# A change to a kernel

A Trainium2 kernel in raw Bass. Each change is traced through the code before it is run; then its result is given, and at the end why.

## The inputs

From the reference program:

~~~python
kernel_name = 'mk_dlrm_tower_d1_rec_r8_01dc1e'
~~~

The reference program's inputs, by name, type and shape:

~~~text
dense_ctx: float32 [1024, 16]
ids: int32 [1024, 32]
tbl_0: float32 [125000, 16]
tbl_1: float32 [1250, 16]
tbl_2: float32 [1000, 16]
tbl_3: float32 [125000, 16]
tbl_4: float32 [125000, 16]
tbl_5: float32 [1250, 16]
tbl_6: float32 [12500, 16]
tbl_7: float32 [1250, 16]
tbl_8: float32 [1000, 16]
tbl_9: float32 [1000, 16]
tbl_10: float32 [1250, 16]
tbl_11: float32 [125000, 16]
tbl_12: float32 [1250, 16]
tbl_13: float32 [12500, 16]
tbl_14: float32 [1250, 16]
tbl_15: float32 [1250, 16]
tbl_16: float32 [1000, 16]
tbl_17: float32 [1000, 16]
tbl_18: float32 [12500, 16]
tbl_19: float32 [125000, 16]
tbl_20: float32 [125000, 16]
tbl_21: float32 [1250, 16]
tbl_22: float32 [125000, 16]
tbl_23: float32 [125000, 16]
tbl_24: float32 [12500, 16]
tbl_25: float32 [125000, 16]
tbl_26: float32 [125000, 16]
tbl_27: float32 [125000, 16]
tbl_28: float32 [12500, 16]
tbl_29: float32 [125000, 16]
tbl_30: float32 [12500, 16]
tbl_31: float32 [1000, 16]
W_top1: float32 [272, 512]
b_top1: float32 [512]
W_top2: float32 [512, 256]
b_top2: float32 [256]
W_top3: float32 [256, 1]
L0_rec_W0: float32 [128, 1024]
L0_rec_b0: float32 [128]
L0_rec_W1: float32 [128, 2048]
L0_rec_b1: float32 [128]
L0_rec_W2: float32 [128, 2048]
L0_rec_b2: float32 [128]
~~~

## The kernel

This version passes the check below. Parts that the changes do not touch are left out, as marked.

~~~python
from contextlib import ExitStack
import concourse.bass as bass
from concourse import mybir
ALU = mybir.AluOpType
AXIS = mybir.AxisListType
ACT = mybir.ActivationFunctionType
F32 = mybir.dt.float32
F32R = mybir.dt.float32r
I32 = mybir.dt.int32
U32 = mybir.dt.uint32
P = 128
FIELDS = 32
EMBED = 16
HALF = 64
QUAD = 4
COLS = QUAD * P
TILES_PER_BLOCK = EMBED // QUAD
ITEM = 2
GROUP = 4
CHUNKS = FIELDS * HALF // P
GROUPS = CHUNKS // GROUP
ITEMS = CHUNKS // ITEM
XROWS = FIELDS + FIELDS // 2
# ... lines 24 to 26 left out
RUN = 8
WRAP = FIELDS - 2
BYTES = 4
TOP1, TOP2 = 512, 256
def number(t):
    return TILES_PER_BLOCK * t[0] + t[1]
def after(t, n):
    return (t[0], t[1] + n)
def uses_of_parity(t):
# ... lines 36 to 62 stand in the diff
def units_to(unit, layers=(1, 2, 3)):
# ... lines 64 to 74 stand in the diff
        self.steady = [len(of_kind(SLOT, kind)) for kind in (WHOLE, *SPLIT)]
        assert all(TILES_PER_BLOCK * n % ring == 0 for n, ring in zip(self.steady, RING))
    def items(self, s):
# ... lines 78 to 89 stand in the diff
            return self.before(kind, number(s)) + self.rank(s, item)
        return TILES_PER_BLOCK * self.steady[kind] * s[0] + self.before(kind, s[1]) + self.rank(s, item)
    def place(self, s, item, ring):
        kind = self.kind(s, item)
        if isinstance(s[0], int):
            return self.entry(s, item) % ring[kind]
        return (self.before(kind, s[1]) + self.rank(s, item)) % ring[kind]
def dlrm_tower(nc, dense_ctx, ids, tables, w_top1, b_top1, w_top2, b_top2, w_top3,
               w0, b0, w1, b1, w2, b2, xcols, out):
    batch = ids.shape[0]
    BLOCKS = batch // P
    TILES = BLOCKS * TILES_PER_BLOCK
    assert len(tables) == FIELDS
    plan = Plan(TILES)
    LAST0, LAST1, LAST2 = (0, GROUP // ITEM - 1), (1, ITEMS - 1), (2, ITEMS - 1)
    with ExitStack() as ctx:
        def sb(name, shape, dt=F32):
            return ctx.enter_context(nc.sbuf_tensor(name, shape, dt))
        def sb_at(name, shape, dt=F32):
            size = BYTES
            for n in shape[1:]:
                size *= n
            tensor = sb(name, shape, dt)
            return tensor, nc.sbuf_base - size
        def over(name, shape, dt, address):
            return nc.alloc_sbuf_tensor_at(name, shape, dt, offset=address)
        def ps(name, shape):
            return ctx.enter_context(nc.psum_tensor(name, shape, F32))
        def sem(name):
            return ctx.enter_context(nc.semaphore(name))
# ... lines 120 to 125 stand in the diff
        dense_parts = sb("dense_parts", [P, batch], F32R)
        wt_dense_parts = sb("wt_dense_parts", [P, TOP1], F32R)
        ident = sb("ident", [P, P])
        bias0 = sb("bias0", [P, 1])
        bias1 = sb("bias1", [P, 1])
        bias_kept = sb("bias_kept", [P, 1])
        bias_last = sb("bias_last", [P, 1])
        neg_last = sb("neg_last", [P, 1])
        last_tiles = sb("last_tiles", [P, 1])
        bt1 = sb("bt1", [P, TOP1 // P])
        bt2 = sb("bt2", [P, TOP2 // P])
        ids_sb = sb("ids_sb", [P, BLOCKS, FIELDS], I32)
        ids_now = sb("ids_now", [P, FIELDS], I32)
# ... lines 139 to 150 stand in the diff
                         for kind in SPLIT]
        unsplit, low = [None], [None]
        for kind in SPLIT:
            unsplit.append([])
            low.append([])
            for r in range(RING[kind]):
                raw, raw_at = sb_at(f"unsplit{kind}{r}", [P, ITEM, COLS])
                unsplit[kind].append(raw)
                low[kind].append(over(f"low{kind}{r}", [P, ITEM, COLS], F32R, raw_at))
        kept = [sb(f"kept{p}", [P, COLS]) for p in range(KEPT)]
        acc_kept = sb("acc_kept", [P, COLS])
        acc_last = sb("acc_last", [P, COLS])
# ... lines 163 to 169 stand in the diff
        wt1_low = over("wt1_low", WT, F32R, shifted_at)
        wt1_high = over("wt1_high", WT, F32R, shifted_at + 2 * TOP1 * BYTES)
        wt2 = over("wt2", WT, F32, emb_at)
        wt2_low = over("wt2_low", WT, F32R, emb_at)
        wt2_high = over("wt2_high", WT, F32R, four_times_at)
        hidden1 = over("hidden1", [P, 2 * TOP1 // P, TOP1], F32, spread_at[0])
        hidden1_low = over("hidden1_low", [P, 2 * TOP1 // P, TOP1], F32R, spread_at[0])
        hidden1_high = over("hidden1_high", [P, 2 * TOP1 // P, TOP1], F32R, spread_at[0] + 2 * TOP1 // P * TOP1 * BYTES)
        y0 = ps("y0", [P, COLS])
        y1 = ps("y1", [P, COLS])
        y2 = [ps(f"y2_{p}", [P, COLS]) for p in range(2)]
        h0 = ps("h0", [P, COLS])
        part = ps("part", [P, COLS])
        h1 = ps("h1", [P, COLS])
        xT = ps("xT", [P, COLS])
# ... lines 185 to 189 left out
        s_ordered = sem("s_ordered")
        s_dense = sem("s_dense")
        s_biases = sem("s_biases")
        s_wt1 = sem("s_wt1")
# ... lines 194 to 206 stand in the diff
        s_dense_high = sem("s_dense_high")
        s_dense_parts = sem("s_dense_parts")
        s_now = sem("s_now")
        s_block = sem("s_block")
# ... lines 211 to 215 left out
        s_xcols = sem("s_xcols")
# ... lines 217 to 219 left out
        s_first_rows = sem("s_first_rows")
# ... lines 221 to 223 left out
        s_made = [sem(f"s_made{kind}") for kind in (WHOLE, *SPLIT)]
        s_high = [None] + [sem(f"s_high{kind}") for kind in SPLIT]
        s_low = [None] + [sem(f"s_low{kind}") for kind in SPLIT]
# ... lines 227 to 229 left out
        s_used = [sem(f"s_used{kind}") for kind in (WHOLE, *SPLIT)]
        s_tail = sem("s_tail")
        s_tail_high = sem("s_tail_high")
        s_tail_low = sem("s_tail_low")
        s_tail_used = sem("s_tail_used")
# ... lines 235 to 241 left out
        s_top_high = sem("s_top_high")
        s_top_low = sem("s_top_low")
# ... lines 244 to 250 left out
        w2_raw = flat(spread[0][:, 6:12, :])
        w0_raw = flat(spread[0][:, 12:14, :])
        w0_wide = flat(spread[1][:, 9:13, :])
        w0_dist = flat(spread[0][:, 14:16, :])
        w_turned = [flat(prod[r][:, :, :]) for r in range(4)]
        dense_wide = flat(spread[1][:, 0:2, :]).rearrange("p (n c) -> p n c", c=P)
        wt_dense = spread[1][:, 2, :]
# ... lines 258 to 264 stand in the diff
                     (1, 1, 0): y1, (1, 1, 1): h0, (1, 1, 2): part, (1, 1, 3): h1,
                     (2, 0, 0): xT, (2, 0, 1): y0, (2, 1, 0): xT, (2, 1, 1): y0,
                     (3, 0, 0): y2[0], (3, 1, 0): y2[1]}
        PREP_GROUPS = 2 + 2 * GROUPS
        block = ctx.enter_context(nc.Block())
        @block.sync
        def _(sp):
# ... lines 272 to 274 left out
            for to, of in ((slice(0, ALL), slice(0, ALL)), (slice(ALL, ALL + MORE), slice(0, MORE))):
                sp.dma_start(w1_raw[0:HALF, to], w1[HALF:P, of]).then_inc(s_w1, 16)
                sp.dma_start(w1_raw[HALF:P, to], w1[0:HALF, of]).then_inc(s_w1, 16)
            for to, of in ((slice(0, ALL), slice(0, ALL)), (slice(ALL, ALL + MORE), slice(0, MORE))):
                sp.dma_start(w2_raw[:, to], w2[:, of]).then_inc(s_w2, 16)
            for to, of in ((bias0[HALF:P, :], b0[HALF:P]), (bias1[0:HALF, :], b1[HALF:P]),
                           (bias_kept[0:HALF, :], b0[0:HALF]), (bias_kept[HALF:P, :], b1[0:HALF]),
                           (bias_last[:, :], b2)):
                sp.dma_start(to, of.rearrange("(p a) -> p a", a=1)).then_inc(s_biases, 16)
            def store_x(t):
                sp.wait_ge(s_xrows, number(t) + 1)
                sp.dma_start(xcols[number(t)], xrows[:, :]).then_inc(s_xcols, 16)
            def load_shifted(t):
                x = xcols[number(t)]
                sp.wait_ge(s_xcols, 16 * (number(t) + 1))
# ... lines 290 to 294 left out
                for j in range(GROUP):
                    sp.dma_start(shifted_tail[FIELDS * j:FIELDS * (j + 1), :],
                                 x[FIELDS // 2:XROWS, :]).then_inc(s_shifted_tail, 16)
            def load_spread(t, g):
                x = xcols[number(t)]
                k = t[1]
                if not (isinstance(t[0], int) and number(t) < 2):
                    item = (2, GROUP // ITEM * (g + 1) - 1)
                    sp.wait_ge(s_made[plan.kind(after(t, -1), item)], plan.entry(after(t, -1), item) + 1)
# ... lines 304 to 323 left out
            sp.wait_ge(s_xcols, 16)
# ... lines 325 to 329 left out
            sp.wait_ge(s_first, 2 * len(FIRST_ORDER))
            sp.wait_ge(s_xcols, 16 * 2)
# ... lines 332 to 344 left out
            sp.wait_ge(s_made[WHOLE], plan.entry((BLOCKS - 1, TILES_PER_BLOCK - 2), LAST0) + 1)
            sp.dma_start(wt1[:, :].rearrange("p (c n) -> p c n", n=TOP1),
                         w_top1[0:2 * P, :].rearrange("(c p) n -> p c n", p=P)).then_inc(s_wt1, 16)
            sp.wait_ge(s_four, TILES)
            sp.dma_start(wt2[:, :].rearrange("p (c n) -> p c n", n=TOP2),
                         w_top2.rearrange("(c p) n -> p c n", p=P)).then_inc(s_wt2, 16)
            for n in range(2):
                sp.wait_ge(s_row, n + 1)
                sp.dma_start(out.rearrange("b a -> a b")[:, TOP1 * n:TOP1 * (n + 1)],
                             y_rows[n][0:1, :]).then_inc(s_out, 16)
            sp.wait_ge(s_out, 32)
        @block.gpsimd
        def _(pool):
            pool.memset(ident[:, :], 0.0).then_inc(s_ones, 1)
# ... lines 359 to 365 stand in the diff
                pool.wait_ge(s_now, b + 1)
                pool.sem_inc(s_block, 1)
            def begin(b):
                pool.wait_ge(s_looked, 16 * FIELDS * b)
                pool.wait_ge(s_emb, b)
                next_ids(b)
            def look_up(f):
                pool.indirect_dma_start(
                    out=looked_up[:, f, :], out_offset=None, in_=tables[f][:, :],
                    in_offset=bass.IndirectOffsetOnAxis(ap=ids_now[:, f:f + 1].bitcast(U32), axis=0),
                ).then_inc(s_looked, 16)
            def split_low(s, item):
                e, kind = plan.entry(s, item), BY_POOL
                pool.wait_ge(s_high[kind], e + 1)
# ... lines 380 to 396 stand in the diff
                            look_up(FIELDS // TILES_PER_BLOCK * quarter + left.pop(0))
# ... lines 398 to 405 stand in the diff
                for f in left:
                    look_up(FIELDS // TILES_PER_BLOCK * quarter + f)
            next_ids(0)
# ... lines 409 to 421 stand in the diff
            with pool.Fori(0, BLOCKS - 2) as i:
                for k in range(START, START + TILES_PER_BLOCK):
                    slot((i, k))
            for k in range(START, 2 * TILES_PER_BLOCK + 1):
                slot((BLOCKS - 2, k))
        @block.tensor
        def _(pe):
            def turn(n, chunks, rows, source):
                if n >= 2:
                    pe.wait_ge(s_stored, n - 1)
                for c in range(chunks):
                    last = pe.transpose(prep[n % 2][0:rows, c, :], source(c), ident[:, :])
                last.then_inc(s_turned, 1)
            def turn_dense():
                pe.wait_ge(s_dense, 16 * 2 * P // COPY)
                for b in range(BLOCKS):
                    last = pe.transpose((y0, y1)[b // GROUP][:, P * (b % GROUP):P * (b % GROUP + 1)], dense_wide[:, b, :],
                                        ident[:, :])
                last.then_inc(s_denseT, 1)
# ... lines 441 to 456 left out
            def turn_x(t):
                pe.wait_ge(s_four, number(t) + 1)
                if not (isinstance(t[0], int) and number(t) == 0):
                    pe.wait_ge(s_xrows, number(t))
                    pe.wait_ge(s_made[WHOLE], plan.entry(after(t, -2), LAST0) + 1)
                for e in range(QUAD):
                    last = pe.transpose(xT[:, P * e:P * (e + 1)],
                                        four_times[:, e, :, :].rearrange("p a f -> p (a f)"), ident[:, :])
                last.then_inc(s_xT, 1)
            def accumulator(s, layer):
                return y2[(s[1] - 1) % 2] if layer == 2 else (y0, y1)[layer]
# ... lines 468 to 474 left out
            def multiply(s, item):
                layer, n = item
# ... lines 477 to 480 left out
                if kind == WHOLE:
                    z = prod[plan.place(s, item, RING)]
                    pe.wait_ge(s_made[kind], e + 1)
                    for c in range(ITEM):
                        w = (w0T, w1T)[layer][:, ITEM * n + c, :]
                        last = pe.matmul(y[:, :], w, z[:, c, :], start=(n == 0 and c == 0),
                                         stop=(item in (LAST0, LAST1) and c == ITEM - 1))
                    last.then_inc(s_used[kind], 1)
                else:
# ... lines 490 to 497 stand in the diff
                if item == TAIL:
                    pe.wait_ge(s_tail_low, number(s) + 2)
                    pe.matmul(y0[:, :], w0T_tail[:, :], tail_parts[:, :], start=False, stop=False).then_inc(s_tail_used, 1)
                    return
                kind = plan.kind(s, item)
# ... lines 503 to 510 stand in the diff
                nxt = after(s, 2)
                turn_after = (2, 4) if (2, 4) in items else TURN_AFTER.get(number(s))
                waiting = None
                for item in items:
                    if item != TAIL:
# ... lines 516 to 518 left out
                    waiting = item if item == TAIL or plan.kind(s, item) != WHOLE else None
                    if item in between:
                        first_unit(between[item])
                    if item == turn_after and (not isinstance(s[0], int) or number(nxt) < TILES):
                        if waiting and item == items[-1]:
# ... lines 524 to 530 left out
            def turn_rotated(t, n, c):
                pe.wait_ge(s_rotated, len(FIRST_ORDER) * t + n + 1)
                for e in range(QUAD):
                    last = pe.transpose(first_shifted[t][c][:, P * e:P * (e + 1)], rotated[t][c][:, P * e:P * (e + 1)],
                                        ident[:, :])
                last.then_inc(s_first, 1)
            for n, c in enumerate(FIRST_ORDER):
# ... lines 538 to 544 stand in the diff
            with pe.Fori(0, BLOCKS - 1) as i:
                for k in range(START, START + TILES_PER_BLOCK):
                    slot((i, k))
            def three_passes(y, w_high, w_low, z_high, z_low, start=False, stop=False):
                pe.matmul(y, w_high, z_high, start=start, stop=False)
                pe.matmul(y, w_low, z_high, start=False, stop=False)
# ... lines 551 to 561 left out
            def top2(unit):
                _, n, m = unit
                pe.wait_ge(s_hidden_low, TOP1 // P * (n + 1))
# ... lines 565 to 567 left out
                for c in range(TOP1 // P):
                    cols = slice(TOP2 * c + P * m, TOP2 * c + P * (m + 1))
                    of = TOP1 // P * n + c
                    last = three_passes(unit_bank[unit][:, :], wt2_high[:, cols], wt2_low[:, cols],
                                        hidden1_high[:, of, :], hidden1_low[:, of, :],
                                        start=(c == 0), stop=(c == TOP1 // P - 1))
                last.then_inc(s_top, 1)
            def top3(unit):
                _, n, _ = unit
                pe.wait_ge(s_relu, units_to((2, n, 1), (1, 2)))
                pe.wait_ge(s_sum2, TILES - 1 + n + 1)
                for c in range(TOP2 // P):
                    last = pe.matmul(unit_bank[unit][0:1, :], wt3[:, c:c + 1], prod[2 * n + c][:, 0, :],
                                     start=(c == 0), stop=(c == TOP2 // P - 1))
                last.then_inc(s_top, 1)
            def first_unit(unit):
                if unit == (1, 0, 0):
                    pe.wait_ge(s_top_high, 3)
                    pe.wait_ge(s_top_low, 3)
                    pe.wait_ge(s_kept1, TILES)
# ... lines 588 to 594 left out
            pe.wait_ge(s_made[plan.kind((BLOCKS - 1, TILES_PER_BLOCK), LAST2)],
# ... lines 596 to 608 left out
            top2((2, 0, 1))
            top2((2, 1, 0))
            top3((3, 0, 0))
            top2((2, 1, 1))
            top3((3, 1, 0))
        @block.scalar
        def _(act):
            TOP_HIGH_AFTER = {(TILES - 1, (2, 2)): (0, 1), (TILES - 1, (2, 3)): (2,), (TILES - 1, (2, 4)): (3,),
                              (TILES, (2, 4)): (4,)}
            RELU_AFTER = {(TILES, (2, 3)): (1, 0, 0), (TILES, (2, 5)): (1, 0, 1), (TILES, (2, 7)): (1, 0, 2)}
            for r, (raw, s_w, landed) in enumerate(((w1_raw, s_w1, 64), (w1_raw, s_w1, 64), (w2_raw, s_w2, 32), (w2_raw, s_w2, 32))):
                act.wait_ge(s_w, landed)
                for half in range(2):
                    first = (2 * GROUP * (r % 2) + CHUNKS * half) * HALF
                    last = act.copy(w_turned[r].rearrange("p (c h i j) -> p h c i j", h=2, i=HALF // RUN, j=RUN)[:, half],
                                    bass.AP(raw.tensor, raw.offset + first,
# ... lines 625 to 631 stand in the diff
            act.wait_ge(s_dense, 16 * 2 * P // COPY)
            act.copy(wt_dense_parts[:, :], wt_dense).then_inc(s_dense_high, 1)
            def take_rows(t):
                b = t[0] + t[1] // TILES_PER_BLOCK
                act.wait_ge(s_looked, 16 * FIELDS * (b + 1))
                act.copy(emb[:, :, :], looked_up[:, :, :]).then_inc(s_emb, 1)
            def repeat_fields(t):
                q = t[1] % TILES_PER_BLOCK
                act.wait_ge(s_emb, t[0] + t[1] // TILES_PER_BLOCK + 1)
                act.wait_ge(s_xT, number(t))
                act.copy(four_times[:, :, :, :],
                         emb[:, :, QUAD * q:QUAD * (q + 1)].rearrange("p f e -> p e f").unsqueeze(2).to_broadcast(
                             [P, QUAD, GROUP, FIELDS])).then_inc(s_four, 1)
            def take_x(t):
                act.wait_ge(s_xT, number(t) + 1)
                act.wait_ge(s_xcols, 16 * number(t))
                act.copy(xrows[:, :], xT[0:XROWS, :]).then_inc(s_xrows, 1)
            def go_on(h, y, half, bias, s_h):
                lanes = slice(half * HALF, half * HALF + HALF)
                for to in (slice(0, HALF), slice(HALF, P)):
                    last = act.activation(h[to, :], y[lanes, :], ACT.Relu, bias=bias[lanes, :])
                last.then_inc(s_h, 1)
            def keep(t, y, half, s_kept):
                lanes = slice(half * HALF, half * HALF + HALF)
                act.activation(kept[t[1] % KEPT][lanes, :], y[lanes, :], ACT.Relu,
                               bias=bias_kept[lanes, :]).then_inc(s_kept, 1)
            def split_high(s, item):
                e, kind = plan.entry(s, item), plan.kind(s, item)
# ... lines 660 to 670 stand in the diff
                    act.wait_ge(s_made[WHOLE], plan.entry(s, LAST1) + 1)
                go_on(h0, y0, 1, bias0, s_h0)
                if not isinstance(s[0], int) or number(s) >= 2:
                    act.wait_ge(s_sum_kept, number(s) - 1)
                keep(after(s, 1), y0, 0, s_kept0)
            def slot(s):
                items = plan.items(s)
                nxt = after(s, 2)
                more = not isinstance(s[0], int) or number(nxt) < TILES
# ... lines 680 to 697 stand in the diff
                            top_high(part)
                    if isinstance(s[0], int) and (number(s), item) in RELU_AFTER:
                        if item == (2, 3):
                            act.wait_ge(s_top_b, 3 * 16)
# ... lines 702 to 714 left out
                if more and x_after is None and LAST1 not in items:
                    take_x(nxt)
                if LAST1 in items:
                    act.wait_ge(s_used[WHOLE], plan.entry(s, LAST1) + 1)
                    if LAST2 in items:
                        act.wait_ge(s_made[plan.kind(s, LAST2)], plan.entry(s, LAST2) + 1)
                    go_on(h1, y1, 0, bias1, s_h1)
# ... lines 722 to 727 stand in the diff
                    copy = act.copy(z_high[0][col][:, :], (z_kept, z_last)[col][:, 0:TOP1])
                elif part == 2:
                    act.wait_ge(s_wt1, 16)
                    copy = act.copy(wt1_high[:, :], wt1[:, :])
                elif part == 3:
                    act.wait_ge(s_wt2, 16)
                    act.wait_ge(s_xT, TILES)
                    act.wait_ge(s_xcols, 16 * TILES)
                    copy = act.copy(wt2_high[:, :], wt2[:, :])
                else:
                    act.wait_ge(s_z, 2 * BLOCKS + col)
                    copy = act.copy(z_high[1][col][:, :], (z_kept, z_last)[col][:, TOP1:2 * TOP1])
                copy.then_inc(s_top_high, 1)
            def relu(unit):
                layer, n, m = unit
                act.wait_ge(s_top, units_to(unit))
                bank = unit_bank[unit][:, :]
                if layer == 1:
                    of = TOP1 // P * n + m
                    act.activation(hidden1[:, of, :], bank, ACT.Relu, bias=bt1[:, m:m + 1])
                    act.activation(hidden1_high[:, of, :], bank, ACT.Relu, bias=bt1[:, m:m + 1]).then_inc(s_relu, 1)
# ... lines 749 to 753 left out
            def take_first(t):
                for n, c in enumerate(FIRST_ORDER):
                    act.wait_ge(s_first, len(FIRST_ORDER) * t + n + 1)
                    act.copy(shifted_tail[:, :] if c == GROUP else shifted[:, c, :], first_shifted[t][c][:, :]).then_inc(
# ... lines 758 to 760 left out
            act.wait_ge(s_tail, 1)
            act.wait_ge(s_made[WHOLE], GROUP // ITEM)
# ... lines 763 to 776 left out
        def _(dve):
# ... lines 778 to 789 left out
            for a in range(GROUP):
                dve.tensor_copy(w0_dist[:, P * a:P * (a + 1)].rearrange("p (j f) -> p j f", f=FIELDS),
                                bass.AP(w0_wide.tensor, w0_wide.offset + a,
                                        [list(w0_wide.ap[0]), [GROUP, GROUP], [2 * FIELDS + 1, FIELDS]])).then_inc(s_sym, 1)
# ... lines 794 to 801 left out
            dve.tensor_copy(w0_dist[:, FIELDS * (H + 1):FIELDS * (H + GROUP)].rearrange("p (a f) -> p a f", f=FIELDS),
                            once.unsqueeze(1).to_broadcast([P, GROUP - 1, FIELDS])).then_inc(s_sym, 1)
# ... lines 804 to 807 left out
            def dense_low():
# ... lines 809 to 814 left out
                dve.tensor_tensor(wt_dense_parts[HALF:P, :], wt_dense[HALF:P, :], wt_dense_parts[HALF:P, :].bitcast(F32),
                                  ALU.subtract).then_inc(s_dense_parts, 1)
            for n, home in enumerate(homes):
# ... lines 818 to 820 left out
                source = prep[1][:, 0, :] if n == 1 else prep[n % 2]
                if n == 1:
                    dve.tensor_copy(home, source).then_inc(s_tail_w, 1)
                    dve.wait_ge(s_tail_w, 1)
                    for quarter in (1, 3):
                        lanes = slice(FIELDS * quarter, FIELDS * (quarter + 1))
                        last = dve.tensor_tensor(w0T_tail[lanes, :], source[lanes, :],
                                                 w0T_tail[lanes, :].bitcast(F32), ALU.subtract)
                    last.then_inc(s_stored, 1)
                elif n in lows:
                    dve.tensor_copy(home, source).then_inc(s_w_high, 1)
# ... lines 832 to 837 stand in the diff
            dve.tensor_scalar(last_tiles[:, :], bias_last[:, :], float(TILES_PER_BLOCK), None, ALU.mult).then_inc(s_neg, 1)
            dve.wait_ge(s_neg, 2)
            dve.wait_ge(s_stored, PREP_GROUPS)
            dve.sem_inc(s_sum2, 1)
            dve.sem_inc(s_z, 1)
            def rotate(t):
                unwrapped_rows = unwrapped[t].rearrange("p (e w) -> p e w", w=XROWS)
# ... lines 845 to 848 left out
                for c in FIRST_ORDER:
                    dve.tensor_copy(rotated[t][c].rearrange("p (e a f) -> p e a f", a=GROUP, f=FIELDS),
                                    bass.AP(unwrapped[t].tensor, unwrapped[t].offset + (c if c < GROUP else FIELDS // 2),
                                            [list(unwrapped[t].ap[0]), [XROWS, QUAD],
                                             [GROUP if c < GROUP else 0, GROUP], [1, FIELDS]])).then_inc(s_rotated, 1)
            def multiply(s, item):
                layer, n = item
                t = after(s, {0: 1, 1: 0, 2: -1}[layer])
                if isinstance(s[0], int) and number(s) < 1 and layer == 0:
                    dve.wait_ge(s_first_rows, len(FIRST_ORDER) * number(t) + {TAIL: 1, (0, 0): 3, (0, 1): 5}[item])
                elif item == (0, 0):
                    dve.wait_ge(s_shifted, 16 * GROUP * (number(t) - 1))
                if item == (0, 0):
                    dve.wait_ge(s_xT, number(t) + 1)
# ... lines 863 to 870 stand in the diff
                if layer == 1:
                    if n == 0:
                        dve.wait_ge(s_h0, number(t) + 1)
                    if n % (GROUP // ITEM) == 0:
                        dve.wait_ge(s_spread[t[1] % 2][n // (GROUP // ITEM)], 16 * uses_of_parity(t))
                if item == (2, 0):
                    dve.wait_ge(s_h1, number(t) + 1)
                e, kind = plan.entry(s, item), plan.kind(s, item)
                if not isinstance(e, int) or e >= RING[kind]:
                    dve.wait_ge(s_used[kind], e - RING[kind] + 1)
                r = plan.place(s, item, RING)
# ... lines 882 to 901 stand in the diff
                e, kind = plan.entry(s, item), BY_DVE
                dve.wait_ge(s_high[kind], e + 1)
                r = plan.place(s, item, RING)
                dve.tensor_tensor(low[kind][r][:, :, :], unsplit[kind][r][:, :, :],
                                  high[kind][r][:, :, :].bitcast(F32), ALU.subtract).then_inc(s_low[kind], 1)
            def first_of_block(t, col):
                if t[1] % TILES_PER_BLOCK:
# ... lines 909 to 922 left out
            def add_last(t):
                dve.wait_ge(s_used[plan.kind(after(t, 1), LAST2)], plan.entry(after(t, 1), LAST2) + 1)
# ... lines 925 to 947 left out
            def top_low(part):
                dve.wait_ge(s_top_high, part + 1)
                n, col = part // 4, part % 2
                if part in (2, 3):
                    low, raw, high = ((wt1_low, wt1, wt1_high), (wt2_low, wt2, wt2_high))[part - 2]
                    dve.tensor_tensor(low[:, :], raw[:, :], high[:, :].bitcast(F32), ALU.subtract).then_inc(s_top_low, 1)
                else:
                    rows = slice(TOP1 * n, TOP1 * (n + 1))
                    dve.tensor_tensor(z_low[col][:, rows], (z_kept, z_last)[col][:, rows],
                                      z_high[n][col][:, :].bitcast(F32), ALU.subtract).then_inc(s_top_low, 1)
            def hidden_low(unit):
                _, n, m = unit
                dve.wait_ge(s_relu, units_to(unit, (1, 2)))
                of = TOP1 // P * n + m
                dve.tensor_tensor(hidden1_low[:, of, :], hidden1[:, of, :], hidden1_high[:, of, :].bitcast(F32),
                                  ALU.subtract).then_inc(s_hidden_low, 1)
# ... lines 964 to 983 stand in the diff
                    if s[1] >= START and item == ADD_KEPT_AFTER:
                        add_kept(after(s, -2))
                    if s[1] >= START and item == FOLD_KEPT_AFTER:
                        fold_kept(after(s, -2))
                    if plan.is_last(s) and item == (2, 0):
                        add_kept(after(s, -2))
# ... lines 990 to 996 stand in the diff
                            top_low(part)
                    if isinstance(s[0], int) and (number(s), item) in HIDDEN_AFTER:
                        hidden_low(HIDDEN_AFTER[number(s), item])
                    if item == (2, 4) and s[1] >= START:
                        fold_last(after(s, -2))
# ... lines 1002 to 1024 left out
def kernel(**inputs):
# ... lines 1026 to 1035 left out
    tiles = batch // P * TILES_PER_BLOCK
# ... lines 1037 to 1044 left out
~~~

## The check

Each version is built for the chip and then run in the instruction-level simulator with its race detector on. The run must end, and the outputs must be finite and agree with the reference within bounds. A version can fail by a data race, a semaphore race, a deadlock, NaN or inf, wrong values, a read of memory that it has not written, or a refusal by the build. The simulator fills memory that was never written with NaN and refuses most reads of bytes that still belong to an earlier tile.

## Change 1, to the kernel above

~~~diff
--- before.py
+++ after.py
@@ -36,27 +36,33 @@
     return TILES_PER_BLOCK // 2 * t[0] + t[1] // 2 + 1
 TAIL = (0, -1)
 SLOT = [(1, 0), (1, 1), (2, 0), (1, 2), (2, 1), (1, 3), (0, 0), (2, 2), TAIL, (1, 4), (0, 1),
-        (2, 3), (1, 5), (2, 4), (1, 6), (2, 5), (1, 7), (2, 6), (2, 7)]
-MADE = SLOT[:-4] + [(2, 6), (2, 5), (1, 7), (2, 7)]
+        (1, 5), (2, 4), (2, 3), (1, 6), (2, 5), (1, 7), (2, 6), (2, 7)]
+MAKE_A, LOW_A, MAKE_B, LOW_B = range(4)
+TAIL_LOW = TAIL + (LOW_A,)
+MADE = [(1, 0), (1, 1), (2, 0), (1, 2), (2, 1), (1, 3), (0, 0), (2, 2), TAIL, (1, 4), (0, 1), TAIL_LOW,
+        (2, 3, MAKE_A), (1, 5), (2, 3, LOW_A), (2, 4), (2, 3, MAKE_B), (1, 6), (2, 3, LOW_B), (2, 6, MAKE_A), (2, 5),
+        (2, 6, LOW_A), (1, 7), (2, 6, MAKE_B), (2, 7), (2, 6, LOW_B)]
 EARLY = {-1: [TAIL, (0, 0), (0, 1)],
          0: [(1, 0), (1, 1), (0, 0), (1, 2), TAIL, (1, 3), (0, 1), (1, 4), (1, 5), (1, 6), (1, 7)]}
+EARLY_MADE = {-1: [TAIL, (0, 0), TAIL_LOW, (0, 1)],
+              0: [(1, 0), (1, 1), (0, 0), (1, 2), TAIL, (1, 3), TAIL_LOW, (0, 1), (1, 4), (1, 5), (1, 6), (1, 7)]}
 TURN_AFTER = {-1: (0, 1), 0: (1, 4)}
 START = 2
 WHOLE, BY_POOL, BY_DVE = range(3)
 SPLIT = (BY_POOL, BY_DVE)
 RING = (4, 4, 2)
-IN_PARTS = (2, 6)
+IN_PARTS = [(2, 3), (2, 6)]
+SPLIT1 = (1, 5)
 LAST_BY_DVE = [(2, 2), (2, 5), (2, 7)]
 ADD_KEPT_AFTER = (1, 1)
 KEPT = 4
 FOLD_KEPT_AFTER = (2, 2)
 LOOKUPS_AFTER = ((0, 0, 2, 0, 0, 3, 3), (0, 0, 1, 1, 1, 2, 2))
 LOOKUPS_FIRST = (0, 1)
-LOOKUPS_BEFORE_TAIL = 4
-def kind_of(item, last):
+def kind_of(item, last, early=False):
     if item[0] < 2:
-        return WHOLE
-    return BY_DVE if item in (LAST_BY_DVE if last else [IN_PARTS]) else BY_POOL
+        return BY_POOL if item == SPLIT1 and not early else WHOLE
+    return BY_DVE if item in (LAST_BY_DVE if last else IN_PARTS) else BY_POOL
 FIRST_UNITS = {(2, 1): (1, 0, 0), (2, 3): (1, 0, 1), (2, 5): (1, 0, 2), (2, 7): (1, 0, 3)}
 UNITS = [(1, 0, 0), (1, 0, 1), (1, 0, 2), (1, 0, 3), (2, 0, 0), (1, 1, 0), (1, 1, 1), (1, 1, 2), (1, 1, 3),
          (2, 0, 1), (2, 1, 0), (3, 0, 0), (2, 1, 1), (3, 1, 0)]
@@ -64,11 +70,11 @@
     return len([u for u in UNITS[:UNITS.index(unit) + 1] if u[0] in layers])
 def slot_items(n, tiles):
     tile = {0: n + 1, 1: n, 2: n - 1}
+    if n == tiles:
+        return [(2, m) for m in range(ITEMS)]
     return [x for x in EARLY.get(n, SLOT) if 0 <= tile[x[0]] < tiles]
-def made_items(items):
-    return [x for x in MADE if x in items] if IN_PARTS in items and (1, 7) in items else items
-def of_kind(items, kind, last=False):
-    return [x for x in items if x != TAIL and kind_of(x, last) == kind]
+def of_kind(items, kind, last=False, early=False):
+    return [x for x in items if x != TAIL and kind_of(x, last, early) == kind]
 class Plan:
     def __init__(self, tiles):
         self.tiles = tiles
@@ -78,12 +84,21 @@
         return slot_items(number(s), self.tiles) if isinstance(s[0], int) else SLOT
     def is_last(self, s):
         return isinstance(s[0], int) and number(s) == self.tiles
+    def is_early(self, s):
+        return isinstance(s[0], int) and number(s) < 1
+    def steps(self, s):
+        if self.is_last(s):
+            return self.items(s)
+        made = EARLY_MADE[number(s)] if self.is_early(s) else MADE
+        return [x for x in made if x[:2] in self.items(s)]
+    def in_parts(self, s, item):
+        return item in IN_PARTS and not self.is_last(s)
     def kind(self, s, item):
-        return kind_of(item, self.is_last(s))
+        return kind_of(item, self.is_last(s), self.is_early(s))
     def before(self, kind, n):
-        return sum(len(of_kind(slot_items(m, self.tiles), kind)) for m in range(-1, n))
+        return sum(len(of_kind(slot_items(m, self.tiles), kind, False, m < 1)) for m in range(-1, n))
     def rank(self, s, item):
-        return of_kind(self.items(s), self.kind(s, item), self.is_last(s)).index(item)
+        return of_kind(self.items(s), self.kind(s, item), self.is_last(s), self.is_early(s)).index(item)
     def entry(self, s, item):
         kind = self.kind(s, item)
         if isinstance(s[0], int):
@@ -120,6 +135,8 @@
         w0T = sb("w0T", [P, GROUP, P])
         w0T_tail = sb("w0T_tail", [P, P], F32R)
         w1T = sb("w1T", [P, CHUNKS, P])
+        w1T_high = sb("w1T_high", [P, ITEM, P], F32R)
+        w1T_low = sb("w1T_low", [P, ITEM, P], F32R)
         w2T_high = sb("w2T_high", [P, CHUNKS, P], F32R)
         w2T_low = sb("w2T_low", [P, CHUNKS, P], F32R)
         wt3 = sb("wt3", [P, TOP2 // P])
@@ -139,12 +156,11 @@
         emb, emb_at = sb_at("emb", [P, FIELDS, EMBED])
         looked_up = sb("looked_up", [P, FIELDS, EMBED])
         four_times, four_times_at = sb_at("four_times", [P, QUAD, GROUP, FIELDS])
-        xrows = sb("xrows", [XROWS, COLS])
+        xrows, xrows_at = sb_at("xrows", [XROWS, COLS])
         shifted, shifted_at = sb_at("shifted", [P, GROUP, COLS])
         shifted_tail, shifted_tail_at = sb_at("shifted_tail", [P, COLS])
         spread, spread_at = zip(*[sb_at(f"spread{p}", [P, CHUNKS, COLS]) for p in range(2)])
         prod = [sb(f"prod{r}", [P, ITEM, COLS]) for r in range(RING[WHOLE])]
-        tail, tail_at = sb_at("tail", [P, COLS])
         tail_high, tail_high_at = sb_at("tail_high", [P, COLS], F32R)
         tail_parts, tail_parts_at = sb_at("tail_parts", [P, COLS], F32R)
         high = [None] + [[sb(f"high{kind}{r}", [P, ITEM, COLS], F32R) for r in range(RING[kind])]
@@ -163,7 +179,7 @@
         z_kept, z_kept_at = sb_at("z_kept", [P, batch])
         z_last, z_last_at = sb_at("z_last", [P, batch])
         z_low = [over("z_kept_low", [P, batch], F32R, z_kept_at), over("z_last_low", [P, batch], F32R, z_last_at)]
-        z_high = [[over("z_high00", [P, TOP1], F32R, tail_at), over("z_high01", [P, TOP1], F32R, tail_high_at)],
+        z_high = [[over("z_high00", [P, TOP1], F32R, xrows_at), over("z_high01", [P, TOP1], F32R, tail_high_at)],
                   [over("z_high10", [P, TOP1], F32R, tail_parts_at), over("z_high11", [P, TOP1], F32R, shifted_tail_at)]]
         WT = [P, 2 * TOP1]
         wt1 = over("wt1", WT, F32, shifted_at)
@@ -194,13 +210,13 @@
         s_wt2 = sem("s_wt2")
         s_top_b = sem("s_top_b")
         s_ones = sem("s_ones")
-        s_zero = sem("s_zero")
         s_ident = sem("s_ident")
         s_neg = sem("s_neg")
         s_sym = sem("s_sym")
         s_turned = sem("s_turned")
         s_stored = sem("s_stored")
         s_w_high = sem("s_w_high")
+        s_w1_high = sem("s_w1_high")
         s_tail_w = sem("s_tail_w")
         s_clear = sem("s_clear")
         s_denseT = sem("s_denseT")
@@ -258,7 +274,7 @@
         FIRST_AT = (3, 9)
         unwrapped = [flat(spread[1][:, n:n + 1, :])[:, 0:QUAD * XROWS] for n in FIRST_AT]
         rotated = [[spread[1][:, n + 1 + c, :] for c in range(GROUP + 1)] for n in FIRST_AT]
-        first_shifted = [[y1, y2[0], y2[1], h1, part], [y2[1], h1, part, y2[0], y2[0]]]
+        first_shifted = [[y1, y2[0], y2[1], h1, part], [y2[1], h1, y2[0], y2[1], part]]
         FIRST_ORDER = [GROUP, 0, 1, 2, 3]
         y_rows = [acc_kept, acc_last]
         unit_bank = {(1, 0, 0): y0, (1, 0, 1): y1, (1, 0, 2): h0, (1, 0, 3): part,
@@ -359,7 +375,6 @@
             pool.wait_ge(s_ones, 1)
             pool.affine_select(out=ident[:, :], in_=ident[:, :], compare_op=ALU.not_equal, fill=1.0,
                                base=0, pattern=[[-1, P]], channel_multiplier=1).then_inc(s_ident, 1)
-            pool.memset(tail_high[:, :].bitcast(F32), 0.0).then_inc(s_zero, 1)
             pool.wait_ge(s_ids, 16)
             def next_ids(b):
                 pool.tensor_copy(ids_now[:, :], ids_sb[:, bass.ds(b, 1), :]).then_inc(s_now, 1)
@@ -380,17 +395,12 @@
                 r = plan.place(s, item, RING)
                 pool.tensor_tensor(low[kind][r][:, :, :], unsplit[kind][r][:, :, :],
                                    high[kind][r][:, :, :].bitcast(F32), ALU.subtract).then_inc(s_low[kind], 1)
-            def split_tail(s):
-                pool.wait_ge(s_tail_high, number(s) + 2)
-                pool.wait_ge(s_tail_used, number(s) + 1)
-                pool.tensor_tensor(tail_parts[:, :], tail[:, :], tail_high[:, :].bitcast(F32),
-                                   ALU.subtract).then_inc(s_tail_low, 1)
             def slot(s):
                 quarter = (s[1] + 2) % TILES_PER_BLOCK
                 b = s[0] + (s[1] + 2) // TILES_PER_BLOCK + 1
                 left = list(range(FIELDS // TILES_PER_BLOCK)) if not isinstance(b, int) or b < BLOCKS else []
                 items = plan.items(s)
-                mine = of_kind(items, BY_POOL, plan.is_last(s))
+                mine = of_kind(items, BY_POOL, plan.is_last(s), plan.is_early(s))
                 def look_up_some(count):
                     for _ in range(count):
                         if left:
@@ -398,8 +408,6 @@
                 look_up_some(LOOKUPS_FIRST[quarter > 0])
                 for n, item in enumerate(mine):
                     split_low(s, item)
-                    if TAIL in items and item == (2, 2):
-                        split_tail(s)
                     if item == (2, 2) and left and quarter == 0:
                         begin(b)
                     look_up_some(LOOKUPS_AFTER[quarter > 0][n])
@@ -409,13 +417,7 @@
             for f in range(FIELDS):
                 look_up(f)
             begin(1)
-            for f in range(LOOKUPS_BEFORE_TAIL):
-                look_up(f)
-            split_tail((0, -1))
-            for f in range(LOOKUPS_BEFORE_TAIL, 3 * LOOKUPS_BEFORE_TAIL):
-                look_up(f)
-            split_tail((0, 0))
-            for f in range(3 * LOOKUPS_BEFORE_TAIL, 3 * FIELDS // TILES_PER_BLOCK):
+            for f in range(3 * FIELDS // TILES_PER_BLOCK):
                 look_up(f)
             for k in range(1, START):
                 slot((0, k))
@@ -490,8 +492,8 @@
                     z = high[kind][plan.place(s, item, RING)]
                     pe.wait_ge(s_high[kind], e + 1)
                     for c in range(ITEM):
-                        for w in (w2T_high, w2T_low):
-                            pe.matmul(y[:, :], w[:, ITEM * n + c, :], z[:, c, :],
+                        for w in (w2T_high, w2T_low) if layer == 2 else (w1T_high, w1T_low):
+                            pe.matmul(y[:, :], w[:, ITEM * n + c if layer == 2 else c, :], z[:, c, :],
                                       start=(n == 0 and c == 0 and w is w2T_high), stop=False)
             def multiply_low(s, item):
                 layer, n = item
@@ -503,8 +505,8 @@
                 z = low[kind][plan.place(s, item, RING)]
                 pe.wait_ge(s_low[kind], plan.entry(s, item) + 1)
                 for c in range(ITEM):
-                    last = pe.matmul(accumulator(s, layer)[:, :], w2T_high[:, ITEM * n + c, :],
-                                     z[:, c, :], start=False, stop=(item == LAST2 and c == ITEM - 1))
+                    w = w2T_high[:, ITEM * n + c, :] if layer == 2 else w1T_high[:, c, :]
+                    last = pe.matmul(accumulator(s, layer)[:, :], w, z[:, c, :], start=False, stop=(item == LAST2 and c == ITEM - 1))
                 last.then_inc(s_used[kind], 1)
             def slot(s, between={}):
                 items = plan.items(s)
@@ -538,7 +540,7 @@
                 turn_rotated(0, n, c)
             slot((0, -1))
             for n, c in enumerate(FIRST_ORDER):
-                pe.wait_ge(s_first_rows, len(FIRST_ORDER) + (1 if c == 3 else 0))
+                pe.wait_ge(s_first_rows, len(FIRST_ORDER) + (2 if c == 3 else 0))
                 turn_rotated(1, n, c)
             for k in range(START):
                 slot((0, k))
@@ -625,7 +627,6 @@
                                             [list(raw.ap[0]), [HALF, 2 * GROUP], [2 * HALF + RUN, HALF // RUN], [1, RUN]]))
                 last.then_inc(s_ordered, 1)
             act.wait_ge(s_biases, 5 * 16)
-            act.wait_ge(s_zero, 1)
             act.wait_ge(s_denseT, 1)
             for n, bank in enumerate((y0, y1)):
                 act.copy(dense_parts[:, TOP1 * n:TOP1 * (n + 1)], bank[:, :])
@@ -660,11 +661,16 @@
                 act.wait_ge(s_made[kind], e + 1)
                 r = plan.place(s, item, RING)
                 act.copy(high[kind][r][:, :, :], unsplit[kind][r][:, :, :]).then_inc(s_high[kind], 1)
-            def part_high(s, c):
-                e = plan.entry(s, IN_PARTS)
+            def part_high(s, item, c):
+                e = plan.entry(s, item)
                 act.wait_ge((s_part, s_made[BY_DVE])[c], e + 1)
-                to = high[BY_DVE][plan.place(s, IN_PARTS, RING)]
+                to = high[BY_DVE][plan.place(s, item, RING)]
                 act.copy(to[:, c, :], part[:, :]).then_inc((s_part_high, s_high[BY_DVE])[c], 1)
+            def tail_highs(s):
+                act.wait_ge(s_tail, number(s) + 2)
+                act.wait_ge(s_tail_used, number(s) + 1)
+                act.copy(tail_parts[0:HALF, :], part[0:HALF, :])
+                act.copy(tail_high[HALF:P, :], part[HALF:P, :]).then_inc(s_tail_high, 1)
             def next_h0(s):
                 act.wait_ge(s_used[WHOLE], plan.entry(s, LAST0) + 1)
                 if LAST1 in plan.items(s):
@@ -680,18 +686,16 @@
                 ready_after = (2, 2) if (2, 2) in items else (0, 0)
                 h0_after = (1, 7) if (2, 4) in items else None
                 x_after = (2, 5) if (2, 5) in items else None
-                last_slot = plan.is_last(s)
-                for item in made_items(items):
-                    if item == TAIL:
-                        act.wait_ge(s_tail, number(s) + 2)
-                        act.wait_ge(s_tail_low, number(s) + 1)
-                        act.copy(tail[0:HALF, :].bitcast(F32R), tail[0:HALF, :])
-                        act.copy(tail_high[HALF:P, :], tail[HALF:P, :]).then_inc(s_tail_high, 1)
-                    elif item == IN_PARTS and not last_slot:
-                        part_high(s, 0)
+                for step in plan.steps(s):
+                    item = step[:2]
+                    if step == TAIL:
+                        tail_highs(s)
+                    elif len(step) == 3:
+                        if step[2] in (MAKE_A, MAKE_B):
+                            part_high(s, item, step[2] // 2)
+                        if step[2] != MAKE_B:
+                            continue
                     elif plan.kind(s, item) != WHOLE:
-                        if item == LAST2 and not last_slot:
-                            part_high(s, 1)
                         split_high(s, item)
                     if isinstance(s[0], int) and (number(s), item) in TOP_HIGH_AFTER:
                         for part in TOP_HIGH_AFTER[number(s), item]:
@@ -722,6 +726,8 @@
                     keep(s, y1, 1, s_kept1)
             def top_high(part):
                 n, col = part // 4, part % 4 % 2
+                if part == 0:
+                    act.wait_ge(s_xcols, 16 * TILES)
                 if part in (0, 1, 4):
                     act.wait_ge(s_tail_used, TILES)
                 if part in (0, 1):
@@ -832,6 +838,12 @@
                     dve.wait_ge(s_w_high, sorted(lows).index(n) + 1)
                     dve.tensor_tensor(lows[n], source, home.bitcast(F32), ALU.subtract).then_inc(s_stored, 1)
                 else:
+                    if n - 2 == SPLIT1[1] // (GROUP // ITEM):
+                        of = ITEM * SPLIT1[1] % GROUP
+                        dve.tensor_copy(w1T_high[:, :, :], source[:, of:of + ITEM, :]).then_inc(s_w1_high, 1)
+                        dve.wait_ge(s_w1_high, 1)
+                        dve.tensor_tensor(w1T_low[:, :, :], source[:, of:of + ITEM, :], w1T_high[:, :, :].bitcast(F32),
+                                          ALU.subtract)
                     dve.tensor_copy(home, source).then_inc(s_stored, 1)
             dve.wait_ge(s_biases, 5 * 16)
             dve.tensor_scalar(neg_last[:, :], bias_last[:, :], -1.0, None, ALU.mult).then_inc(s_neg, 1)
@@ -863,8 +875,8 @@
                 if item == TAIL:
                     if not isinstance(t[0], int) or number(t) > 1:
                         dve.wait_ge(s_shifted_tail, 16 * GROUP * (number(t) - 1))
-                    dve.wait_ge(s_tail_low, number(t))
-                    dve.tensor_tensor(tail[:, :], shifted_tail[:, :], xT[:, :], ALU.mult).then_inc(s_tail, 1)
+                    part_free(s, item)
+                    dve.tensor_tensor(part[:, :], shifted_tail[:, :], xT[:, :], ALU.mult).then_inc(s_tail, 1)
                     return
                 x = shifted if layer == 0 else spread[t[1] % 2]
                 b = (xT, h0, h1)[layer]
@@ -882,20 +894,35 @@
                 z = prod[r][:, :, :] if kind == WHOLE else unsplit[kind][r][:, :, :]
                 dve.tensor_tensor(z, x[:, ITEM * n:ITEM * (n + 1), :],
                                   b[:, :].unsqueeze(1).to_broadcast([P, ITEM, COLS]), ALU.mult).then_inc(s_made[kind], 1)
-            def make_part(s, c):
-                e = plan.entry(s, IN_PARTS)
-                if c == 0 and (not isinstance(e, int) or e >= RING[BY_DVE]):
-                    dve.wait_ge(s_used[BY_DVE], e - RING[BY_DVE] + 1)
-                if c == 1:
+            def part_free(s, item):
+                before = IN_PARTS.index(item) if item != TAIL else 0
+                if before:
+                    dve.wait_ge(s_low[BY_DVE], plan.entry(s, IN_PARTS[before - 1]) + 1)
+                elif item != TAIL and TAIL in plan.items(s):
+                    dve.wait_ge(s_tail_low, number(s) + 2)
+                elif not isinstance(s[0], int) or number(s) >= START:
+                    dve.wait_ge(s_low[BY_DVE], plan.entry(after(s, -1), IN_PARTS[-1]) + 1)
+                elif number(s) == 0:
+                    dve.wait_ge(s_tail_low, 1)
+            def make_part(s, item, c):
+                e = plan.entry(s, item)
+                if c == 0:
+                    if not isinstance(e, int) or e >= RING[BY_DVE]:
+                        dve.wait_ge(s_used[BY_DVE], e - RING[BY_DVE] + 1)
+                    part_free(s, item)
+                else:
                     dve.wait_ge(s_part_low, e + 1)
-                elif not isinstance(e, int) or e >= 1:
-                    dve.wait_ge(s_low[BY_DVE], e)
-                dve.tensor_tensor(part[:, :], spread[(s[1] - 1) % 2][:, ITEM * IN_PARTS[1] + c, :], h1[:, :],
+                dve.tensor_tensor(part[:, :], spread[(s[1] - 1) % 2][:, ITEM * item[1] + c, :], h1[:, :],
                                   ALU.mult).then_inc((s_part, s_made[BY_DVE])[c], 1)
-            def part_low(s, c):
-                e = plan.entry(s, IN_PARTS)
+            def part_low(s, item, c):
+                if item == TAIL:
+                    dve.wait_ge(s_tail_high, number(s) + 2)
+                    dve.tensor_tensor(tail_parts[HALF:P, :], part[HALF:P, :], tail_high[HALF:P, :].bitcast(F32),
+                                      ALU.subtract).then_inc(s_tail_low, 1)
+                    return
+                e = plan.entry(s, item)
                 dve.wait_ge((s_part_high, s_high[BY_DVE])[c], e + 1)
-                r = plan.place(s, IN_PARTS, RING)
+                r = plan.place(s, item, RING)
                 dve.tensor_tensor(low[BY_DVE][r][:, c, :], part[:, :], high[BY_DVE][r][:, c, :].bitcast(F32),
                                   ALU.subtract).then_inc((s_part_low, s_low[BY_DVE])[c], 1)
             def split_low(s, item):
@@ -964,20 +991,17 @@
             def slot(s):
                 waiting = None
                 items = plan.items(s)
-                in_parts = IN_PARTS in items and not plan.is_last(s)
-                for item in made_items(items):
-                    whole_item = not (in_parts and item == IN_PARTS)
-                    mine = item != TAIL and whole_item and plan.kind(s, item) == BY_DVE
-                    if whole_item:
+                for step in plan.steps(s):
+                    item = step[:2]
+                    mine = item != TAIL and len(step) == 2 and plan.kind(s, item) == BY_DVE
+                    if len(step) == 2:
                         multiply(s, item)
+                    elif step[2] in (LOW_A, LOW_B):
+                        part_low(s, item, step[2] // 2)
                     else:
-                        make_part(s, 0)
-                    if in_parts and item == (2, 5):
-                        part_low(s, 0)
-                    if in_parts and item == LAST1:
-                        make_part(s, 1)
-                    if in_parts and item == LAST2:
-                        part_low(s, 1)
+                        make_part(s, item, step[2] // 2)
+                    if len(step) == 3 and step[2] != MAKE_B:
+                        continue
                     if waiting:
                         split_low(s, waiting)
                     waiting = item if mine else None
@@ -990,7 +1014,7 @@
                     if plan.is_last(s) and item == (2, 3):
                         add_kept(after(s, -1))
                         fold_kept(after(s, -1))
-                    if item == (2, 3) and s[1] >= START:
+                    if item == ((1, 5) if (1, 5) in items else (2, 3)) and s[1] >= START:
                         add_last(after(s, -2))
                     if isinstance(s[0], int) and (number(s), item) in TOP_LOW_AFTER:
                         for part in TOP_LOW_AFTER[number(s), item]:
~~~

### Trace

1. The diff, in order.
 - SLOT, MADE and EARLY_MADE: (2,3) and (2,6) are made in parts, TAIL gains a TAIL_LOW step, and (1,5) becomes BY_POOL outside early slots.
 - Plan: `steps`, `is_early`, `in_parts`, and early-aware `kind`, `before` and `rank`.
 - SBUF: `w1T_high` and `w1T_low` are added, `tail` is removed, and z_high00 moves onto `xrows`.
 - Semaphores: `s_zero` goes and `s_w1_high` comes.
 - `first_shifted[1]` changes banks. The Pool memset and `split_tail` go.
 - PE: w1 operands for the split item, and a first-rows wait of 5+2.
 - ACT: `tail_highs`, `part_high` per item, the step loop, and an `s_xcols` wait in `top_high(0)`.
 - DVE: `w1T` splitting, TAIL into PSUM `part`, `part_free`, `make_part`, `part_low`, the step loop, and a moved `add_last`.

2. Ring counts. Per slot, WHOLE is (1,0),(1,1),(1,2),(1,3),(0,0),(1,4),(0,1),(1,6),(1,7) = 9, BY_POOL is (2,0),(2,1),(2,2),(1,5),(2,4),(2,5),(2,7) = 7, and BY_DVE is (2,3),(2,6) = 2. 4·9, 4·7 and 4·2 divide by 4, 4 and 2, so the assert holds. Within each kind SLOT order equals MADE order, so `rank` matches both production and consumption. Slot 0 has (1,5) as WHOLE, and `before(..., m < 1)` counts it so.

3. Space. `tail` gave 2048 bytes per partition; the two new weights take 2·128·4 = 1024 each. The net is zero. `xrows` has 48 partitions, but its columns are reserved on all 128, and z_high00 needs 2048 bytes, the same size.

4. Does z_high00 overwrite live `xrows`? `top_high(0)` waits `s_xcols` for 16*TILES, so every store has landed. The last `take_x` precedes the last of those stores. This closes.

5. Who writes `w1T_high` and `w1T_low`? In prep group n = 4 (n-2 == 5//2), `of` = 10 % 4 = 2, so source chunks 2 and 3 are chunks 10 and 11, those of item 5. The subtraction waits `s_w1_high` 1, takes one PSUM input, and precedes the `s_stored` increment on the same queue. PE uses `w1T_high[:, c, :]`, index c, with start False because n = 5. y1's group closes at (1,7), after the low multiply is flushed. This closes.

6. `part` at start-up. Slot -1's TAIL waits `s_first_rows` 1, when ACT has copied bank `part` out. PE's `turn_rotated(1, 0, GROUP)` rewrites `part` after `slot((0, -1))`, where PE waits `s_tail_low` 1, which DVE raises after its own read and after `s_tail_high`. Slot 0's TAIL waits for 6 rows, so the new contents are copied out. For t=1, c=0 and c=3 share y2[1]. c=0 is the second copied, so 5+2 is right.

7. Can slot -1 stall? DVE's TAIL_LOW precedes (0,1) and waits ACT's `s_tail_high`. ACT has a printed `act.wait_ge(s_made[WHOLE], GROUP // ITEM)` = 2, which needs (0,1). Is ACT's slot -1 before that wait? The line is left out. ACT's `take_first(1)` needs PE's sixth `s_first`, issued after PE's slot -1, which itself needs `s_tail_high`. So ACT's slot -1 runs before `take_first(1)`, and the waits read as its guard; no printed line puts them earlier.

8. `part` in steady slots. TAIL at slot n ≥ 2 waits s_low for slot n-1's (2,6). (2,3) waits `s_tail_low` n+2, whose step comes earlier. Half 1 waits `s_part_low`. (2,6) waits s_low of (2,3). Slot 1's TAIL has no wait of its own. Is slot 0's TAIL_LOW ordered before it? DVE's (2,0) in slot 1 waits `s_h1`, which follows ACT's wait on `s_used` of (1,7), which follows PE's wait on `s_tail_low` 2. Slot TILES-1 has no TAIL, and `part_free` takes the previous (2,6).

9. Tail values. `tail_parts[0:64]` comes from ACT and [64:128] from DVE as part minus high. The old zeroed lower half of `tail_high` served only the Pool subtraction. ACT waits `s_tail_used` n+1 before overwriting. No NaN bytes reach the printed PE matmul.

10. Pool lookups. The first rows sum 0+8 and 1+7, giving 8 for seven items. `begin` at (2,2) comes before the first nonzero count in quarter 0. The start-up loop gives 24, as 4+8+12 did.

11. Hooks keyed by item. ACT's hook for (2,3) now fires at MAKE_B, after (2,4). In slot TILES-1, TOP_HIGH_AFTER therefore issues parts 0,1, then 3, then 2. `top_low(part)` waits `s_top_high` for part+1, so `top_low(2)` waits 3, which part 3 already satisfies. Does it then race `act.copy(wt1_high, wt1)`? That depends on TOP_LOW_AFTER, left out. If the hook is at (2,6), (1,7) or later, DVE has passed (2,6) LOW_A, waiting `s_part_high` for a copy that ACT issues after part 2. The Trainium skill describes ACT as strict FIFO. If the hook is at (2,5) or earlier, only (2,3)'s highs were waited on, and they precede part 2: a race.

12. PE's first unit waits `s_top_high` and `s_top_low` 3. By slot TILES, PE has waited highs that ACT issues after all of slot TILES-1, so the ACT side is covered. The DVE side is covered too if `top_low(2)` sits in slot TILES-1.

13. `add_last` moves to (1,5). It waits the previous slot's (2,7) use, which does not depend on this slot's parts. No cycle appears. ACT's LOW steps `continue`, so no hook fires twice.

14. Weighing. `part`'s sharing closes by waits at every trip. The riskiest new access is `top_low(2)` on wt1_high. The printed lines leave it ordered if its hook lies at or after (2,6), through `s_part_high`; otherwise a data race comes first. The forecast leans to a pass, with that race as the main danger.

Verdict before the run: it passes the check (chance of passing: 57 in 100).

### Result

The version failed with a data race.

~~~text
RaceCondition: Single-core race (core 0)
WRITE(wt2_high_66) without proper synchronization with prior op READ(z_high00_57) which is DVE instruction #934, but this WRITE is only synchronized with DVE instructions through #933.
Prior Instruction I-3628 : DVE TensorTensor wait:S[s_top_high]>=1 out=[dt.float32r@z_kept_low_55_set:[[1024, 128], [1, 512]]] in=[dt.float32@z_kept_set:[[1024, 128], [1, 512]], dt.float32@z_high00_57_set:[[512, 128], [1, 512]]] op=AluOpType.subtract  update:S[s_top_low]++1
[cut]
~~~

## Trying a fix

The message puts the ACT write of `wt2_high` against DVE #934, the `s_top_high>=1` subtraction of `top_low(0)`, which reads `z_high00`; ACT is ordered only through #933. `wt2_high` starts at `four_times_at` and holds 4096 bytes per partition; `four_times` has 2048, so it covers `xrows` too. The diff line that moved `z_high00` to `xrows_at` put it under that copy, and no wait could keep its value for PE's later units. It needs 2048 bytes elsewhere. Chunk 5 of `spread[0]` was last read by (2,2) of slot TILES-1, which ACT awaits before part 0, and is rewritten only by `relu((1, 1, 1))`, after all (1,0,m) units. The order slip of step 11 is mended too: parts 2 and 3 both go after (2,4), in order, so a count of 3 again means part 2. The message is cut after the prior instruction.

~~~diff
--- before.py
+++ after.py
@@ -180,5 +180,5 @@
         z_last, z_last_at = sb_at("z_last", [P, batch])
         z_low = [over("z_kept_low", [P, batch], F32R, z_kept_at), over("z_last_low", [P, batch], F32R, z_last_at)]
-        z_high = [[over("z_high00", [P, TOP1], F32R, xrows_at), over("z_high01", [P, TOP1], F32R, tail_high_at)],
+        z_high = [[over("z_high00", [P, TOP1], F32R, spread_at[0] + 5 * COLS * BYTES), over("z_high01", [P, TOP1], F32R, tail_high_at)],
                   [over("z_high10", [P, TOP1], F32R, tail_parts_at), over("z_high11", [P, TOP1], F32R, shifted_tail_at)]]
         WT = [P, 2 * TOP1]
@@ -616,5 +616,5 @@
         @block.scalar
         def _(act):
-            TOP_HIGH_AFTER = {(TILES - 1, (2, 2)): (0, 1), (TILES - 1, (2, 3)): (2,), (TILES - 1, (2, 4)): (3,),
+            TOP_HIGH_AFTER = {(TILES - 1, (2, 2)): (0, 1), (TILES - 1, (2, 4)): (2, 3),
                               (TILES, (2, 4)): (4,)}
             RELU_AFTER = {(TILES, (2, 3)): (1, 0, 0), (TILES, (2, 5)): (1, 0, 1), (TILES, (2, 7)): (1, 0, 2)}
~~~

The new home no longer meets `wt2_high`, adds no space, and its neighbours in time are ordered by `s_made` before and `s_top` after. Issuing part 2 before part 3 restores what the counts of `s_top_high` mean; both wait only for loads, stores and turns of earlier slots. The risks are the left-out `TOP_LOW_AFTER` and first-layer unit code, and another fault of this large change that the race hid. A pass is more likely than not. Chance of passing: 73 in 100.

The patched version passed the check.

The pass confirms that nothing overlaps `z_high00` harmfully in chunk 5 of `spread[0]`; the second hunk was not run alone, whether it was needed rests on `TOP_LOW_AFTER`, which is left out, and the patched version was not run on a chip. The words "rewritten only by `relu((1, 1, 1))`" leave out a write: `hidden_low((1, 1, 1))` writes chunk 5 too, through `hidden1_low`, but after that relu. The fault is cured and nothing given up. By the printed lines the `s_xcols` wait in `top_high(0)` is now needless. "no wait could keep its value" is too strong: part 3, moved later behind a wait on `s_top`, could. That PE reads it rests on left-out lines.

## Why change 1 failed

An alias takes bytes, not a name: two values whose lifetimes cross may not share them, and a write must be ordered after the earlier read. The rule comes from the race message and the extents in `over`. ACT's `top_high(3)` waits `s_wt2`, `s_xT` and `s_xcols`, none raised by that read. Before the change `z_high00` stood on `tail`, clear of `wt2_high`.

A chip could be harmed too: the code puts two live operands on the same bytes, so the DVE read can see weights.

The trace in hindsight. Step 4 went wrong. It asked only whether `z_high00` overwrites live `xrows` and answered "every store has landed", assuming that the name `xrows` was the only user of those bytes. Step 3's sums are right, but it measured `z_high00` against `xrows` alone and not against the aliases that reach there. `top_high(3)`'s waits show one: `s_xcols` at 16*TILES makes sense only if that copy writes over `xrows`.

Step 12's ordering on the ACT side holds, but order does not help there: by then `top_high(3)` has written over `z_high00`. Step 14 named `top_low(2)` as the riskiest access; the failing pair is `top_high(3)` against `top_low(0)`.

Step 11's order 0, 1, 3, 2 is correct, but its possible race was not what the run reported, and no run tested it alone. The patched version hooks parts 2 and 3 both at (2,4), so the sequence is 0, 1, 2, 3 again.

To carry over. When a change moves a fixed-address alias onto another buffer, list by byte range every alias that reaches there, including one that starts in the preceding buffer and is longer than it, and check that their lifetimes do not cross and that each write is ordered after the earlier uses of its bytes.
